# A change to a kernel

A Trainium2 kernel in raw Bass. Each change is traced through the code before it is run; then its result is given, and at the end why.

## The inputs

The reference program's inputs, by name, type and shape:

~~~text
x: float32 [2, 2048, 512]
cond_1024: float32 [2, 512]
L0_cond_Wx: float32 [512, 512]
L0_cond_Wh: float32 [512, 512]
L0_cond_b: float32 [512]
L0_ffn_w1: float32 [2048, 512]
L0_ffn_b1: float32 [2048]
L0_ffn_w2: float32 [512, 2048]
L0_ffn_b2: float32 [512]
~~~

## The kernel

This version passes the check below. Parts that the changes do not touch are left out, as marked.

~~~python
from contextlib import ExitStack
import concourse.bass as bass
from concourse import mybir
ALU = mybir.AluOpType
ACT = mybir.ActivationFunctionType
F32 = mybir.dt.float32
BF16 = mybir.dt.bfloat16
F16 = mybir.dt.float16
U16 = mybir.dt.uint16
I16 = mybir.dt.int16
# ... lines 11 to 16 stand in the diff
FT = F // P
COLS = P
CHUNKS = COLS // BATCH
STEPS = T // CHUNKS
SEAM = COLS - BATCH
GUESS = 20
FIXED = 12
assert FIXED % 4 == 0 and STEPS % 2 == 0
F16_BOUND = 60000.0
LEFT_OUT = 2.0 ** -11
WH_SCALE = 256.0
SEAM_TOL = 2.0 ** -17
GTOK = 512
NTOK = BATCH * T
GROUPS = NTOK // GTOK
SLOTS_PER_GROUP = GTOK // COLS
FIRST_GROUP = (STEPS - GUESS) // SLOTS_PER_GROUP
assert FIRST_GROUP * SLOTS_PER_GROUP == STEPS - GUESS == FIXED
X_ORDER = tuple((i + FIRST_GROUP) % GROUPS for i in range(GROUPS))
HALF = GTOK // 2
# ... lines 37 to 43 left out
KEPT, SPILL = 4, 3
LAST = 4
# ... lines 46 to 62 stand in the diff
EPS = 1e-8
ROUND = 1.5 * 2.0 ** 23
ACT_MAX = 255.0
W_MIN, W_MAX = -128.0, 127.0
LOWEST = -1.0e30
BITS_UNIT = 2.0 ** -24
HQ_RING = 8
OWN = (0, 4, 8, 12)
# ... lines 71 to 81 stand in the diff
            return ctx.enter_context(nc.sbuf_tensor(name, shape, dt))
        def sem(name):
            return ctx.enter_context(nc.semaphore(name))
# ... lines 85 to 87 left out
        def part(at, words, dtype=F32):
            area = arena[:, at:at + words]
            return area if dtype == F32 else area.bitcast(dtype)
        xw_words = STEPS * KT * COLS
# ... lines 92 to 97 left out
        states = states_flat.rearrange("p (s k c) -> p s k c", k=KT, c=COLS)
# ... lines 99 to 102 left out
        fixed = fixed_flat.rearrange("p (s k c) -> p s k c", k=KT, c=COLS)
# ... lines 104 to 106 left out
        after_fixed = work + fixed_words
        wh_sb = part(after_fixed, 2048).rearrange("p (k n) -> p k n", k=KT)
        wh_high = part(after_fixed + 2048, 1024, F16).rearrange("p (k n) -> p k n", k=KT)
        guess = part(after_fixed + 3072, 512, F16).rearrange("p (a k c) -> p a k c", a=2, k=KT)
# ... lines 111 to 116 stand in the diff
        keep_flat = part(keep_at, KEPT * keep_words)
        keep = keep_flat.rearrange("p (g f t) -> p g f t", g=KEPT, f=FT)
# ... lines 119 to 126 stand in the diff
        last_keep = part(0, last_tiles * GTOK).rearrange("p (f t) -> p f t", f=last_tiles)
        xb = part(last_tiles * GTOK, KT * GTOK).rearrange("p (k t) -> p k t", k=KT)
# ... lines 129 to 132 left out
        w1t = w1_words[:, :].bitcast(F16).rearrange("p (k f) -> p k f", k=KT)
# ... lines 134 to 145 left out
        id32 = sb("id32", [P, P], F32)
        ones = sb("ones", [1, P], F32)
        b_sb = sb("b_sb", [P, KT], F32)
        b1_sb = sb("b1_sb", [P, FT], F32)
        b2_sb = sb("b2_sb", [P, KT], F32)
        w1_absmax = sb("w1_absmax", [P, FT], F32)
        w1_scale = sb("w1_scale", [P, FT], F32)
# ... lines 153 to 156 left out
        slot_max = sb("slot_max", [P, 2 + STEPS], F32)
        seam_max = sb("seam_max", [P, 3], F32)
        wh_max = sb("wh_max", [P, 1], F32)
# ... lines 160 to 168 stand in the diff
        s_hid_inv = sb("s_hid_inv", [P, 1], F32)
        s1 = sb("s1", [P, FT], F32)
        s1_inv = sb("s1_inv", [P, FT], F32)
        s1_bits = sb("s1_bits", [P, FT], F32)
        late_max = sb("late_max", [P, FT - LATE], F32)
        hid_parts = sb("hid_parts", [P, SCALED_PAIRS + FT - LATE], F32)
        bq1 = sb("bq1", [P, FT], F32)
        t1 = sb("t1", [P, FT], F32)
        scale1 = sb("scale1", [P, FT], F32)
        bias1 = sb("bias1", [P, FT], F32)
        s2 = sb("s2", [P, KT], F32)
        s2_inv = sb("s2_inv", [P, KT], F32)
        s2_bits = sb("s2_bits", [P, KT], F32)
        bq2 = sb("bq2", [P, KT], F32)
        t2 = sb("t2", [P, KT], F32)
        bank = ctx.enter_context(nc.psum_tensor("bank", [P, 8, 512], F32))
# ... lines 185 to 189 left out
        b12_in = sem("b12_in")
# ... lines 191 to 208 left out
        kept_10 = sem("kept_10")
# ... lines 210 to 214 left out
        guess_z = sem("guess_z")
        guess_ready = sem("guess_ready")
# ... lines 217 to 222 stand in the diff
        error_ready = sem("error_ready")
        error_link = sem("error_link")
        fixed_copied = sem("fixed_copied")
        seams_moved = sem("seams_moved")
        stat_link = sem("stat_link")
        stat_ready = sem("stat_ready")
        stat_turned = sem("stat_turned")
        row_ready = sem("row_ready")
# ... lines 231 to 242 stand in the diff
        acc_seen = sem("acc_seen")
        acc_kept = sem("acc_kept")
# ... lines 245 to 252 left out
        sums_scale_ready = sem("sums_scale_ready")
# ... lines 254 to 266 left out
        xT_v = xT.rearrange("(k p) (g t) -> g p k t", p=P, t=GTOK)
        yT_v = yT.rearrange("(k p) (g t) -> g k p t", p=P, t=GTOK)
# ... lines 269 to 280 stand in the diff
        def wx_part(c, r):
            return wx_sb[:, 2 * c:2 * c + 2, r * HALF:(r + 1) * HALF]
# ... lines 283 to 298 left out
        def _(sp):
# ... lines 300 to 333 left out
            sp.wait_ge(w1_turned, 16 * FT)
            sp.wait_ge(w_in_free, 2 + 2 * KT)
# ... lines 336 to 338 left out
            piece = keep_words // QUARTERS
# ... lines 340 to 346 stand in the diff
                    nc.sync.dma_start(spill[s, :, n * piece:(n + 1) * piece],
                                      keep_flat[:, at:at + piece]).then_inc(spilled[n], 16)
            def fetch(s, quarters):
                sp.wait_ge(relu_ready, (s + 1) * (PAIRS - len(OWN)))
                sp.wait_ge(own_ready, (s + 1) * len(OWN))
                for n in quarters:
                    sp.wait_ge(spilled[n], 16 * SPILL)
                    if s > 0:
                        sp.wait_ge(fetched[n], 16 * s)
# ... lines 356 to 414 left out
        def _(pe):
# ... lines 416 to 455 left out
            def products(n, at, state):
# ... lines 457 to 461 left out
                for j in range(KT):
# ... lines 463 to 468 left out
                    mm.then_inc(z_ready, 1)
            def main_pass(first):
                with pe.Fori(0, STEPS // 2) as half:
                    s = half * 2
                    for par in range(2):
                        if par == 1:
                            pe.wait_ge(kept_10, 2 * (GROUPS - 1))
# ... lines 476 to 486 stand in the diff
                for j, k in ((0, 0), (1, 0), (0, 1), (1, 1), (2, 0), (3, 0)):
                    add(j, k)
                pe.wait_ge(error_ready, 2 * t)
                for j, k in ((0, 2), (0, 3), (1, 2), (1, 3)):
                    mm = add(j, k)
                mm.then_inc(fixed_z, 1)
                for j, k in ((2, 1), (2, 2), (2, 3), (3, 1), (3, 2), (3, 3)):
                    mm = add(j, k)
                mm.then_inc(fixed_z, 1)
# ... lines 496 to 566 left out
            p7(i, n + 2)
# ... lines 568 to 583 stand in the diff
            pe.wait_ge(small_in, 32)
# ... lines 585 to 635 stand in the diff
                pe.wait_ge(q_ready, turn + KT)
                first_products(turn, q[:, turn - 4])
            pe.wait_ge(q_ready, LAST_TURN + KT)
# ... lines 639 to 642 left out
            pe.wait_ge(acc_kept, all_kept - 1)
# ... lines 644 to 694 left out
        def _(act):
# ... lines 696 to 798 left out
            def exact_tanh(n, src, dst):
                for j in range(KT):
                    act.wait_ge(sum_ready, n * KT + j + 1)
                    nc.scalar.activation(dst(j), src(j), ACT.Tanh).then_inc(state_ready, 1)
            def early_steps(first):
                with act.Fori(0, FIXED // 2) as half:
                    s = half * 2
                    for par in range(2):
                        exact_tanh(first + s + par, lambda j: fixed[:, s + par, j, :],
                                   lambda j: states[:, s + par + 1, j, :])
            def late_step(first, s, par):
# ... lines 810 to 829 stand in the diff
                for par in range(2):
                    late_step(0, half * 2 + par, par)
            act.wait_ge(w2_turned, 16 * KT)
            with act.Fori(covered // 2, STEPS // 2 - 1) as half:
# ... lines 834 to 846 stand in the diff
                with act.Fori(FIXED // 2, STEPS // 2) as half:
                    for par in range(2):
# ... lines 849 to 872 stand in the diff
                        act.wait_ge(kept_seen, (turn - 2) * PAIRS + pair + 1)
                    if staged and pair % (PAIRS // QUARTERS) == 0:
                        act.wait_ge(spilled[pair * QUARTERS // PAIRS], (staged[-1] + 1) * 16)
# ... lines 876 to 920 left out
        def _(dve):
            def linked(ins, link, value):
# ... lines 923 to 928 stand in the diff
                par = g % 2
                dve.wait_ge(w_landed[par], g * 8 + (16 - 8 * par))
                src = w_in[:, par, :].rearrange("p (a d) -> p a d", a=n)
                cols = slice(first, first + n)
                linked(nc.vector.tensor_reduce(absmax[:, cols], src, AX_X, ALU.max,
                                               apply_absolute_value=True), w_link, g * W_LINKS + 1)
# ... lines 935 to 1021 left out
            def add_early(n, at, s):
                for j in range(KT):
                    dve.wait_ge(z_ready, n * KT + j + 1)
                    nc.vector.tensor_tensor(fixed[:, s, j, :], bank[:, at + j, 0:COLS], xw[:, s, j, :],
                                            ALU.add).then_inc(sum_ready, 1)
            def add_late(n, at, s):
                for j in range(KT):
                    z = bank[:, at + j, 0:COLS]
                    dve.wait_ge(z_ready, n * KT + j + 1)
                    nc.vector.tensor_tensor(z, z, xw[:, s, j, :], ALU.add).then_inc(sum_ready, 1)
# ... lines 1032 to 1046 stand in the diff
                        largest_of(first + s + par, s + par)
# ... lines 1048 to 1115 stand in the diff
                                            states[:, STEPS, lo:hi, :], AX_XY, ALU.max)
                    linked(nc.vector.tensor_tensor(seam_diff[:, lo:hi, 0:SEAM],
# ... lines 1118 to 1122 left out
                           stat_link, base + 2 * i + 2)
                dve.wait_ge(state_ready, done - 1)
# ... lines 1125 to 1135 stand in the diff
                if tokens(g) < FIRST_GROUP:
                    group = fixed_flat[:, at:at + KT * GTOK]
# ... lines 1138 to 1195 stand in the diff
                    out = q_ints[:, Q_SLOT[TURNS[turn]], k, :].rearrange("p (s c) -> p s c", c=COLS)
                    last = nc.vector.tensor_scalar(out, states_of[:, k], s_in_inv[:, :], 0.0,
                                                   ALU.mult, ALU.max)
                last.then_inc(q_ready, 1)
            for turn in range(1, AHEAD):
                quantise(turn)
            columns = 0
            for turn, g in enumerate(TURNS):
# ... lines 1204 to 1210 stand in the diff
                                            ALU.max).then_inc(kept_seen, 1)
                    columns += 1
            for f, width in ((LATE, 2), (LATE + 2, 2), (LATE + 4, 2), (LATE + 6, 1), (LATE + 7, 1)):
                if f == FT - 2:
                    dve.wait_ge(half_ready, 1)
                else:
                    dve.wait_ge(acc_ready, (GROUPS - 1) * PAIRS + f // 2 + 1)
                last = nc.vector.tensor_reduce(late_max[:, f - LATE:f - LATE + width],
# ... lines 1219 to 1264 left out
            def hidden_group(g, source, fetches=None):
                for f in OWN:
# ... lines 1267 to 1270 left out
                    if fetches is not None:
                        dve.wait_ge(fetched[f * QUARTERS // FT], fetches * 16)
# ... lines 1273 to 1276 left out
            for f in OWN[:2]:
                hidden_pair(0, f, keep[:, 0, f:f + 2, :])
# ... lines 1279 to 1286 stand in the diff
            for f in OWN[2:]:
                hidden_pair(0, f, keep[:, 0, f:f + 2, :])
# ... lines 1289 to 1325 left out
~~~

## The check

Each version is built for the chip and then run in the instruction-level simulator with its race detector on. The run must end, and the outputs must be finite and agree with the reference within bounds. A version can fail by a data race, a semaphore race, a deadlock, NaN or inf, wrong values, a read of memory that it has not written, or a refusal by the build. The simulator fills memory that was never written with NaN and refuses most reads of bytes that still belong to an earlier tile.

## Change 1, to the kernel above

~~~diff
--- before.py
+++ after.py
@@ -11,6 +11,7 @@
 I32 = mybir.dt.int32
 AX_X = mybir.AxisListType.X
 AX_XY = mybir.AxisListType.XY
+AX_XYZ = mybir.AxisListType.XYZ
 P = 128
 BATCH, T, D, F = 2, 2048, 512, 2048
 KT = D // P
@@ -46,17 +47,29 @@
 HELD = (8, 9, 10, 11)
 PLACE = {0: 0, 1: 1, 2: 2, 3: 3, 5: 0, 6: 1, 7: 2}
 SPILLED = (5, 6, 7)
-TURNS = (5, 6, 7, 3, 0, 1, 2, LAST)
+TURNS = (1, 5, 6, 7, 3, 0, 2, LAST)
+TOKENS = (5, 3, 6, 4, 7, 0, 1, 2)
 def tokens(g):
-    return (g + FIRST_GROUP) % GROUPS
-STORED_AT = {5: 0, 6: 3, 7: 0, 3: 3, 0: 0, 1: 1, 2: 2}
-Q_SLOT = (0, 1, 2, 3, 6, 5, 4, 7)
+    return TOKENS[g]
+STORED_AT = {1: 1, 5: 0, 6: 3, 7: 0, 3: 3, 0: 0, 2: 2}
+Q_SLOT = {5: 5, 6: 4, 7: 7, 3: 0, 0: 1, 2: 2, LAST: 6}
 AHEAD = 2
 assert GROUPS == KEPT + SPILL + 1
 QUARTERS = 4
 PAIRS = FT // 2
 LAST_TURN = GROUPS - 1
-UNCHECKED = 2
+UNCHECKED = 14
+UNCHECKED_KEPT = 10
+FIRST_BANK = (0, 1, 2, 3, 0, 1, 6, 4, 5, 2, 3, 0, 1, 6, 4, 5)
+SCALE_ROW_BANK, SCALE_BANK = 0, 1
+ROW_BANK, COUNT_BANK = 7, 7
+BESIDE_FIX = {5: (0, 3), 6: (3, 6), 7: (6, 9), 8: (9, 12), 9: (12, 15), 10: (15, 16),
+              11: (16, 19), 12: (19, 22)}
+def holder_of(i):
+    before = [e for e in range(i) if FIRST_BANK[e] == FIRST_BANK[i]]
+    return before[-1] if before else None
+def first_tile(i):
+    return (i + 2) % FT
 ACC_RING = 4
 LATE = HELD[0]
 SCALED_PAIRS = (GROUPS - 1) * PAIRS + LATE // 2
@@ -71,11 +84,10 @@
 Y_RING = KT
 TOGETHER = 3
 IDLE_START = 7
-IDLE_STATES = (5, 2, 1)
 IDLE_HIDDEN = (4, 1, 3)
 IDLE_BANK = 7
 SPARE_BANK, HIDDEN_BANK = 4, 5
-STAT_LINKS = 6
+SEAM_LINKS = 4
 def rnn_ffn_program(nc, xT, h0T, wx, wh, bT, w1, b1T, w2, b2T, ident, yT):
     with ExitStack() as ctx:
         def sb(name, shape, dt):
@@ -111,6 +123,9 @@
         error = guess
         idle_in = part(after_fixed + 3584, GTOK // 2, BF16)
         seam_diff = part(after_fixed + 3584, 512).rearrange("p (k c) -> p k c", k=KT)
+        error_first = part(after_fixed + 3584, GTOK // 2, F16).rearrange("p (k c) -> p k c", k=KT)
+        def error_of(t):
+            return error_first if t == 0 else error[:, t % 2]
         keep_words = FT * GTOK
         keep_at = xw_words + D - keep_words
         assert keep_at + KEPT * keep_words == work + keep_words
@@ -119,8 +134,10 @@
         rings = work + keep_words
         hidden = part(rings, HQ_RING * GTOK // 2, U16).rearrange("p (r t) -> p r t", r=HQ_RING)
         hq = part(rings, HQ_RING * GTOK // 2, F16).rearrange("p (r t) -> p r t", r=HQ_RING)
-        q_first_ints = part(rings, KT * GTOK // 2, U16).rearrange("p (k t) -> p k t", k=KT)
-        q_first = part(rings, KT * GTOK // 2, F16).rearrange("p (k t) -> p k t", k=KT)
+        first_at = xw_words + D
+        assert first_at == keep_at + STORED_AT[TURNS[0]] * keep_words
+        q_first_ints = part(first_at, KT * GTOK // 2, U16).rearrange("p (k t) -> p k t", k=KT)
+        q_first = part(first_at, KT * GTOK // 2, F16).rearrange("p (k t) -> p k t", k=KT)
         u_own = part(rings + HQ_RING * GTOK // 2, GTOK, I16).rearrange(
             "p (r t) -> p r t", r=2)
         last_tiles = FT - len(HELD)
@@ -160,9 +177,10 @@
         error_max = sb("error_max", [P, 1], F32)
         stat = sb("stat", [P, 1], F32)
         stat_row = sb("stat_row", [1, 1], F32)
-        seam_over = sb("seam_over", [P, 3], F32)
+        seam_over = sb("seam_over", [P, 4], F32)
+        guess_row = sb("guess_row", [1, 1], F32)
         ones_col = sb("ones_col", [P, 1], F32)
-        redo_flag = sb("redo_flag", [1, 1], I32)
+        redo_flag = sb("redo_flag", [1, 2], I32)
         s_in = sb("s_in", [P, 1], F32)
         s_in_inv = sb("s_in_inv", [P, 1], F32)
         s_hid = sb("s_hid", [P, 1], F32)
@@ -217,6 +235,7 @@
         z_ready = sem("z_ready")
         sum_ready = sem("sum_ready")
         state_ready = sem("state_ready")
+        fix_bits_set = sem("fix_bits_set")
         fixed_laid = sem("fixed_laid")
         fixed_z = sem("fixed_z")
         fixed_ready = sem("fixed_ready")
@@ -231,12 +250,18 @@
         stat_spread = sem("stat_spread")
         seams_judged = sem("seams_judged")
         seams_counted = sem("seams_counted")
+        row_known = sem("row_known")
+        row_spread = sem("row_spread")
+        again_link = sem("again_link")
         q_again = sem("q_again")
+        scales_again = sem("scales_again")
         made_again = sem("made_again")
+        kept_again = sem("kept_again")
         flag_ready = sem("flag_ready")
         flag_seen = sem("flag_seen")
         repair_begun = sem("repair_begun")
         sc_link = sem("sc_link")
+        first_kept = sem("first_kept")
         q_ready = sem("q_ready")
         acc_ready = sem("acc_ready")
         half_ready = sem("half_ready")
@@ -269,12 +294,14 @@
         xTk_v = xT.rearrange("(k p) (g t) -> g k p t", p=P, t=GTOK)
         w1_v = w1.rearrange("(i a p) d -> i p a d", a=4, p=P)
         w2_v = w2.rearrange("(i p) f -> i p f", p=P)
-        def load_flag(engine):
-            return engine.value_load(redo_flag[:, :], min_val=0, max_val=P)
-        def while_seams_differ(engine, flag, repair, then=lambda: None):
-            with engine.If(flag != 0):
+        def seams_flag(engine):
+            return engine.value_load(redo_flag[:, 0:1], min_val=0, max_val=P)
+        def redo_wanted(engine):
+            return engine.value_load(redo_flag[:, 1:2], min_val=0, max_val=P)
+        def while_seams_differ(engine, redo, repair, then):
+            with engine.If(redo != 0):
                 with engine.Fori(1, CHUNKS) as r:
-                    again = load_flag(engine)
+                    again = seams_flag(engine)
                     with engine.If(again != 0):
                         repair(r)
                 then()
@@ -340,7 +367,7 @@
             per = PAIRS // QUARTERS
             for s, g in enumerate(SPILLED):
                 for n in range(QUARTERS):
-                    sp.wait_ge(acc_kept, ACC_RING + s * PAIRS + (n + 1) * per)
+                    sp.wait_ge(acc_kept, ACC_RING + TURNS.index(g) * PAIRS + (n + 1) * per)
                     if s > 0:
                         sp.wait_ge(spilled[n], 16 * s)
                     at = STORED_AT[g] * keep_words + n * piece
@@ -476,11 +503,12 @@
                             pe.wait_ge(added_01, GROUPS - 1)
                         products(first + s + par, 4 - 4 * par, lambda k: states[:, s + par, k, :])
             def fix_step(t):
-                at, par = 4 * (t % 2), (t - 1) % 2
                 def add(j, k):
-                    return nc.tensor.matmul(bank[:, at + j, BATCH:COLS],
+                    at = 4 + 2 * (t % 2) + j // 2
+                    first = (j % 2) * COLS
+                    return nc.tensor.matmul(bank[:, at, first + BATCH:first + COLS],
                                             wh_high[:, k, j * P:(j + 1) * P],
-                                            error[:, par, k, 0:SEAM], start=False,
+                                            error_of(t - 1)[:, k, 0:SEAM], start=False,
                                             stop=(k == KT - 1), skip_group_check=True)
                 pe.wait_ge(fixed_laid, t)
                 pe.wait_ge(error_ready, 2 * t - 1)
@@ -568,16 +596,16 @@
             p2(i, n + 3)
             p4(i, n + 4)
             p3(i, n + 5)
-            def spread_stat(n, meanwhile=lambda: None):
+            def turn_stat(n, at):
                 pe.wait_ge(stat_ready, n + 1)
-                nc.tensor.transpose(bank[0:1, 0, 0:P], stat[:, :], id32[:, :]).then_inc(stat_turned, 1)
-                meanwhile()
-                pe.wait_ge(row_ready, n + 1)
-                nc.tensor.matmul(bank[:, 1, 0:1], ones[:, :], stat_row[:, :], start=True,
+                nc.tensor.transpose(bank[0:1, at, 0:P], stat[:, :], id32[:, :]).then_inc(stat_turned, 1)
+            def spread_guess():
+                pe.wait_ge(row_ready, 1)
+                nc.tensor.matmul(bank[:, SCALE_BANK, 0:1], ones[:, :], guess_row[:, :], start=True,
                                  stop=True).then_inc(stat_spread, 1)
             def count_seams(n, width):
                 pe.wait_ge(seams_judged, n + 1)
-                nc.tensor.matmul(bank[0:1, 2, 0:width], ones_col[:, :], seam_over[:, 0:width],
+                nc.tensor.matmul(bank[0:1, COUNT_BANK, 0:width], ones_col[:, :], seam_over[:, 0:width],
                                  start=True, stop=True).then_inc(seams_counted, 1)
             pe.wait_ge(wh_in, 16)
             pe.wait_ge(h0_in, 16)
@@ -585,51 +613,89 @@
             pe.wait_ge(ones_set, 2)
             pe.wait_ge(state_ready, KT)
             main_pass(0)
-            for t in range(1, FIXED + 1):
-                fix_step(t)
             pe.wait_ge(w2_turned, 16 * KT)
             def keep_going(n, at=IDLE_BANK):
                 idle_products(n, at, w1t[:, 0, 0:P], w1t[:, 0, 0:GTOK])
-            pe.wait_ge(fixed_ready, 2 * (FIXED - 1))
-            keep_going(IDLE_STATES[0])
-            spread_stat(0, lambda: keep_going(IDLE_STATES[1]))
-            keep_going(IDLE_STATES[2])
-            count_seams(0, 3)
-            def first_pair(states_in, pair, made, by_k=False, last=False):
-                tiles = [(f, k) for f in (2 * pair, 2 * pair + 1) for k in range(KT)]
-                if by_k:
-                    tiles.sort(key=lambda t: t[1])
-                for f, k in tiles:
-                    if by_k and f == 0:
-                        pe.wait_ge(q_ready, k + 1)
-                    mm = nc.tensor.matmul(bank[:, f % 8, :], w1t[:, k, f * P:(f + 1) * P],
-                                          states_in[:, k, :], start=(k == 0), stop=(k == KT - 1))
-                    if last and f == FT - 2 and k == KT - 1:
+            for at in range(4, 8):
+                bits = nc.tensor.matmul(bank[:, at, 0:2 * COLS], w1t[:, 0, 0:P],
+                                        w1t[:, 0, 0:2 * COLS], start=True, stop=True)
+            bits.then_inc(fix_bits_set, 1)
+            def first_product(f, k, states_in, at):
+                return nc.tensor.matmul(bank[:, at, :], w1t[:, k, f * P:(f + 1) * P],
+                                        states_in[:, k, :], start=(k == 0), stop=(k == KT - 1))
+            def unchecked_product(n, made):
+                i, k = n // KT, n % KT
+                mm = first_product(first_tile(i), k, q_first, FIRST_BANK[i])
+                if i % 2 == 1 and k == KT - 1:
+                    mm.then_inc(made, 1)
+            def wait_tile_kept(i):
+                if i % 2 == 0:
+                    pe.wait_ge(first_kept, i // 2 + 1)
+                else:
+                    pe.wait_ge(acc_kept, ACC_RING + i // 2 + 1)
+            def unchecked_products(first, end):
+                for n in range(first, end):
+                    if n < KT:
+                        pe.wait_ge(q_ready, n + 1)
+                    if n % KT == 0 and holder_of(n // KT) is not None:
+                        wait_tile_kept(holder_of(n // KT))
+                    unchecked_product(n, acc_ready)
+            fix_step(1)
+            turn_stat(0, SCALE_ROW_BANK)
+            fix_step(2)
+            spread_guess()
+            for t in range(3, FIXED + 1):
+                fix_step(t)
+                if t in BESIDE_FIX:
+                    unchecked_products(*BESIDE_FIX[t])
+            pe.wait_ge(fixed_ready, 2 * FIXED)
+            unchecked_products(BESIDE_FIX[FIXED][1], 9 * KT)
+            turn_stat(1, ROW_BANK)
+            unchecked_products(9 * KT, 12 * KT)
+            count_seams(0, 4)
+            unchecked_products(12 * KT, UNCHECKED * KT)
+            def first_pair(states_in, pair, last=False):
+                for f in (2 * pair, 2 * pair + 1):
+                    for k in range(KT):
+                        mm = first_product(f, k, states_in, f % 8)
+                    if last and f == FT - 2:
                         mm.then_inc(half_ready, 1)
-                mm.then_inc(made, 1)
-            def first_products(turn, states_in, done=0, last=False):
-                for pair in range(done, PAIRS):
+                mm.then_inc(acc_ready, 1)
+            def first_products(turn, states_in, last=False):
+                for pair in range(PAIRS):
                     pe.wait_ge(acc_kept, turn * PAIRS + pair + 1)
-                    first_pair(states_in, pair, acc_ready, last=last)
-            for pair in range(UNCHECKED):
-                first_pair(q_first, pair, acc_ready, by_k=(pair == 0))
+                    first_pair(states_in, pair, last=last)
             pe.wait_ge(flag_ready, 1)
             def repair(r):
+                pe.wait_ge(acc_kept, ACC_RING + UNCHECKED_KEPT // 2)
                 pe.wait_ge(seams_moved, r)
                 pe.sem_inc(repair_begun, 1)
                 main_pass(r * STEPS)
-                spread_stat(r)
+                turn_stat(r + 1, ROW_BANK)
                 count_seams(r, 2)
                 pe.wait_ge(flag_ready, r + 1)
                 pe.sem_inc(flag_seen, 1)
             def first_again():
+                pe.wait_ge(row_known, 1)
+                nc.tensor.matmul(bank[:, SCALE_BANK, 0:1], ones[:, :], stat_row[:, :], start=True,
+                                 stop=True).then_inc(row_spread, 1)
                 pe.wait_ge(q_again, KT)
-                for pair in range(UNCHECKED):
-                    first_pair(q_first, pair, made_again)
-            while_seams_differ(pe, load_flag(pe), repair,
-                               first_again)
-            first_products(0, q_first, done=UNCHECKED)
-            for turn in range(1, 4):
+                for n in range(UNCHECKED * KT):
+                    if n % KT == 0 and holder_of(n // KT) is not None:
+                        pe.wait_ge(kept_again, holder_of(n // KT) // 2 + 1)
+                    unchecked_product(n, made_again)
+            while_seams_differ(pe, redo_wanted(pe), repair, first_again)
+            unchecked_products(UNCHECKED * KT, FT * KT)
+            pe.wait_ge(q_ready, 1 + KT)
+            for pair in range(PAIRS):
+                if pair < 4:
+                    for at in (2 * pair, 2 * pair + 1):
+                        if at in FIRST_BANK:
+                            wait_tile_kept(max(i for i in range(FT) if FIRST_BANK[i] == at))
+                else:
+                    pe.wait_ge(acc_kept, PAIRS + pair + 1)
+                first_pair(q[:, Q_SLOT[TURNS[1]]], pair)
+            for turn in range(2, 4):
                 pe.wait_ge(q_ready, turn + KT)
                 first_products(turn, q[:, Q_SLOT[TURNS[turn]]])
             with pe.Fori(4, GROUPS - 1) as turn:
@@ -810,20 +876,26 @@
                 exact_tanh(first + s, lambda j: bank[:, 4 - 4 * par + j, 0:COLS],
                            lambda j: states[:, s + 1, j, :])
             def lay_fixed(t):
-                at = 4 * (t % 2)
                 if t > 2:
                     act.wait_ge(fixed_ready, 2 * (t - 2))
-                else:
-                    act.wait_ge(state_ready, (STEPS - 2 + t) * KT + KT)
-                nc.scalar.activation(bank[:, at:at + KT, 0:COLS], fixed[:, t - 1], ACT.Identity,
-                                     scale=WH_SCALE).then_inc(fixed_laid, 1)
+                at = 4 + 2 * (t % 2)
+                laid = bank[:, at:at + 2, 0:2 * COLS].rearrange("p a (k c) -> p a k c", k=2)
+                nc.scalar.activation(laid, fixed[:, t - 1].rearrange("p (a k) c -> p a k c", a=2),
+                                     ACT.Identity, scale=WH_SCALE).then_inc(fixed_laid, 1)
             def fix_tanh(t):
-                at = 4 * (t % 2)
                 for a in range(2):
+                    at = 4 + 2 * (t % 2) + a
                     act.wait_ge(fixed_z, 2 * (t - 1) + a + 1)
                     nc.scalar.activation(fixed[:, t - 1, 2 * a:2 * a + 2, :],
-                                         bank[:, at + 2 * a:at + 2 * a + 2, 0:COLS], ACT.Tanh,
+                                         bank[:, at, 0:2 * COLS].rearrange("p (k c) -> p k c", k=2),
+                                         ACT.Tanh,
                                          scale=1.0 / WH_SCALE).then_inc(fixed_ready, 1)
+            def keep_tile(out, f, at, cols=slice(0, GTOK)):
+                return nc.scalar.activation(out[:, cols], bank[:, at, cols], ACT.Identity,
+                                            bias=bq1[:, f:f + 1], scale=s1_bits[:, f:f + 1])
+            def keep_first(i, cols=slice(0, GTOK)):
+                f = first_tile(i)
+                return keep_tile(keep[:, STORED_AT[TURNS[0]], f, :], f, FIRST_BANK[i], cols)
             early_steps(0)
             covered = X_ORDER[2] * SLOTS_PER_GROUP
             with act.Fori(FIXED // 2, covered // 2) as half:
@@ -834,13 +906,30 @@
                 for par in range(2):
                     late_step(0, half * 2 + par, par)
             late_step(0, STEPS - 2, 0)
+            late_step(0, STEPS - 1, 1)
+            act.wait_ge(fix_bits_set, 1)
             lay_fixed(1)
-            late_step(0, STEPS - 1, 1)
             lay_fixed(2)
+            def first_pairs_kept(first, end):
+                for pair in range(first, end):
+                    act.wait_ge(acc_ready, pair + 1)
+                    if pair == UNCHECKED_KEPT // 2 - 1:
+                        act.wait_ge(error_ready, 2 * FIXED + 2)
+                    keep_first(2 * pair).then_inc(first_kept, 1)
+                    keep_first(2 * pair + 1).then_inc(acc_kept, 1)
             for t in range(1, FIXED + 1):
                 fix_tanh(t)
                 if t + 2 <= FIXED:
                     lay_fixed(t + 2)
+                if t == FIXED - 3:
+                    act.wait_ge(sums_scale_ready, 1)
+                    act.wait_ge(acc_ready, 1)
+                    keep_first(0, slice(0, HALF))
+                elif t == FIXED - 2:
+                    keep_first(0, slice(HALF, GTOK)).then_inc(first_kept, 1)
+                elif t == FIXED - 1:
+                    keep_first(1).then_inc(acc_kept, 1)
+            first_pairs_kept(1, UNCHECKED_KEPT // 2)
             act.wait_ge(flag_ready, 1)
             def repair(r):
                 early_steps(r * STEPS)
@@ -849,24 +938,31 @@
                         late_step(r * STEPS, half * 2 + par, par)
                 act.wait_ge(flag_ready, r + 1)
                 act.sem_inc(flag_seen, 1)
-            while_seams_differ(act, load_flag(act), repair,
-                               lambda: act.wait_ge(made_again, UNCHECKED))
+            def kept_once_more():
+                act.wait_ge(scales_again, 1)
+                for pair in range(UNCHECKED_KEPT // 2):
+                    act.wait_ge(made_again, pair + 1)
+                    keep_first(2 * pair)
+                    keep_first(2 * pair + 1).then_inc(kept_again, 1)
+                act.wait_ge(made_again, UNCHECKED // 2)
+            while_seams_differ(act, redo_wanted(act), repair, kept_once_more)
+            first_pairs_kept(UNCHECKED_KEPT // 2, PAIRS)
             def keep_pair(out, f, first_kept=None):
                 for e in range(2):
-                    kept = nc.scalar.activation(out[:, e, :], bank[:, (f + e) % 8, :], ACT.Identity,
-                                                bias=bq1[:, f + e:f + e + 1],
-                                                scale=s1_bits[:, f + e:f + e + 1])
+                    kept = keep_tile(out[:, e, :], f + e, (f + e) % 8)
                     if e == 0 and first_kept is not None:
                         kept.then_inc(first_kept, 1)
                 kept.then_inc(acc_kept, 1)
-            act.wait_ge(sums_scale_ready, 1)
             for turn, g in enumerate(TURNS[:-1]):
+                if turn == 0:
+                    continue
                 at = STORED_AT[g]
-                staged = [s for s, h in enumerate(SPILLED) if STORED_AT[h] == at and s < turn]
-                if at in (1, 2):
-                    act.wait_ge(q_ready, KT + GROUPS - 3 + at)
-                if turn == 1:
-                    act.wait_ge(q_ready, KT + SPILL - 1)
+                staged = [s for s, h in enumerate(SPILLED)
+                          if STORED_AT[h] == at and TURNS.index(h) < turn]
+                if at == 2:
+                    act.wait_ge(q_ready, KT + GROUPS - 1)
+                if turn == 2:
+                    act.wait_ge(q_ready, KT + SPILL)
                 for pair in range(PAIRS):
                     act.wait_ge(acc_ready, turn * PAIRS + pair + 1)
                     if turn >= 2:
@@ -923,6 +1019,7 @@
                 ins.then_inc(link, 1)
                 dve.wait_ge(link, value)
             nc.vector.memset(idle_in, 0.0).then_inc(idle_set, 1)
+            nc.vector.memset(seam_over[:, 3:4], 0.0)
             dve.sem_inc(w_in_free, 2)
             W_LINKS = 6
             def begin_integers(g, scales, inverses, absmax, first, n):
@@ -1032,15 +1129,14 @@
             def largest_of(n, s):
                 dve.wait_ge(state_ready, n * KT + KT)
                 nc.vector.tensor_reduce(slot_max[:, bass.ds(s, 1)], states[:, s, :, :], AX_XY, ALU.max)
-            def early_steps(first, largest):
+            def early_steps(first):
                 with dve.Fori(0, FIXED // 2) as half:
                     s = half * 2
                     for par in range(2):
                         add_early(first + s + par, 4 - 4 * par, s + par)
-                        if largest:
-                            largest_of(first + s + par, s + par)
-            def late_steps(first):
-                with dve.Fori(FIXED // 2, STEPS // 2) as half:
+                        largest_of(first + s + par, s + par)
+            def late_steps(first, until):
+                with dve.Fori(FIXED // 2, until // 2) as half:
                     s = half * 2
                     for par in range(2):
                         add_late(first + s + par, 4 - 4 * par, s + par)
@@ -1048,68 +1144,53 @@
             def first_errors():
                 for a in range(2):
                     dve.wait_ge(state_ready, STEPS * KT + 2 * a + 2)
-                    nc.vector.tensor_tensor(error[:, 0, 2 * a:2 * a + 2, 0:SEAM],
+                    nc.vector.tensor_tensor(error_first[:, 2 * a:2 * a + 2, 0:SEAM],
                                             states[:, STEPS, 2 * a:2 * a + 2, 0:SEAM],
                                             states[:, 0, 2 * a:2 * a + 2, BATCH:COLS],
                                             ALU.subtract).then_inc(error_ready, 1)
-                dve.wait_ge(error_ready, 2)
-                linked(nc.vector.tensor_reduce(error_max[:, :], error[:, 0, :, 0:SEAM], AX_XY, ALU.max,
-                                               apply_absolute_value=True), error_link, 1)
-                nc.vector.tensor_scalar(seam_max[:, 1:2], error_max[:, :], LEFT_OUT, None, ALU.mult)
+            def largest_first_error():
+                linked(nc.vector.tensor_reduce(error_max[:, :], error_first[:, :, 0:SEAM], AX_XY,
+                                               ALU.max, apply_absolute_value=True), error_link, 3)
+                nc.vector.tensor_scalar(seam_max[:, 1:2], error_max[:, :], LEFT_OUT, None,
+                                        ALU.mult).then_inc(error_link, 1)
+            def largest_unfixed():
+                linked(nc.vector.tensor_reduce(slot_max[:, STEPS - 1:STEPS],
+                                               states[:, STEPS - 1:STEPS + 1, :, :], AX_XYZ,
+                                               ALU.max), error_link, 1)
+                nc.vector.tensor_reduce(stat[:, :], slot_max[:, 1:STEPS], AX_X,
+                                        ALU.max).then_inc(stat_ready, 1)
             def fix_pair(t, a):
                 dve.wait_ge(fixed_ready, 2 * (t - 1) + a + 1)
                 nc.vector.tensor_tensor(error[:, t % 2, 2 * a:2 * a + 2, 0:SEAM],
-                                        fixed[:, t - 1, 2 * a:2 * a + 2, BATCH:COLS],
+                                        fixed[:, t - 1, 2 * a:2 * a + 2, 0:SEAM],
                                         states[:, t, 2 * a:2 * a + 2, BATCH:COLS],
                                         ALU.subtract).then_inc(error_ready, 1)
-            def fixes():
-                first_errors()
-                for t in range(1, FIXED):
-                    for a in range(2):
-                        fix_pair(t, a)
-                    nc.vector.tensor_reduce(slot_max[:, t:t + 1], fixed[:, t - 1, :, :], AX_XY, ALU.max)
-                    if t == 1:
-                        nc.vector.tensor_reduce(slot_max[:, STEPS:STEPS + 1], states[:, STEPS, :, :],
-                                                AX_XY, ALU.max)
-                for a in range(2):
-                    if a == 0:
-                        fix_pair(FIXED, a)
-                    else:
-                        dve.wait_ge(fixed_ready, 2 * FIXED)
-                    slot = (FIXED, STEPS + 1)[a]
-                    nc.vector.tensor_reduce(slot_max[:, slot:slot + 1],
-                                            fixed[:, FIXED - 1, 2 * a:2 * a + 2, :], AX_XY,
-                                            ALU.max).then_inc(error_link, 1)
-            def last_seam():
-                dve.wait_ge(error_ready, 2 * FIXED + 2)
-                nc.vector.tensor_reduce(seam_max[:, 2:3], error[:, FIXED % 2, :, 0:SEAM], AX_XY,
-                                        ALU.max, apply_absolute_value=True).then_inc(error_link, 1)
-            dve.wait_ge(kept_10, 2 * (GROUPS - 1))
-            early_steps(0, False)
-            late_steps(0)
-            fixes()
-            def largest_state():
-                nc.vector.tensor_reduce(stat[:, :], slot_max[:, 1:STEPS + 2], AX_X,
+            def largest_fixed(t):
+                return nc.vector.tensor_reduce(slot_max[:, t:t + 1], fixed[:, t - 1, :, :], AX_XY,
+                                               ALU.max)
+            def largest_state(until):
+                nc.vector.tensor_reduce(stat[:, :], slot_max[:, 1:until], AX_X,
                                         ALU.max).then_inc(stat_ready, 1)
             def judge_seams(width):
                 nc.vector.tensor_scalar(seam_over[:, 0:width], seam_max[:, 0:width], SEAM_TOL, None,
                                         ALU.is_gt).then_inc(seams_judged, 1)
             def largest_row(n):
                 dve.wait_ge(stat_turned, n + 1)
-                nc.vector.tensor_reduce(stat_row[:, :], bank[0:1, 0, 0:P], AX_X,
+                return nc.vector.tensor_reduce(stat_row[:, :], bank[0:1, ROW_BANK, 0:P], AX_X, ALU.max)
+            def largest_guess():
+                dve.wait_ge(stat_turned, 1)
+                nc.vector.tensor_reduce(guess_row[:, :], bank[0:1, SCALE_ROW_BANK, 0:P], AX_X,
                                         ALU.max).then_inc(row_ready, 1)
-            def state_scale(n):
-                dve.wait_ge(stat_spread, n + 1)
-                linked(nc.vector.tensor_scalar(s_in[:, :], bank[:, 1, 0:1], EPS, 1.0 / ACT_MAX,
-                                               ALU.max, ALU.mult), stat_link, n * STAT_LINKS + 1)
-                linked(nc.vector.reciprocal(s_in_inv[:, :], s_in[:, :]), stat_link,
-                       n * STAT_LINKS + 2)
+            def state_scale(link, done):
+                linked(nc.vector.tensor_scalar(s_in[:, :], bank[:, SCALE_BANK, 0:1], EPS,
+                                               1.0 / ACT_MAX, ALU.max, ALU.mult), link, done + 1)
+                linked(nc.vector.reciprocal(s_in_inv[:, :], s_in[:, :]), link, done + 2)
             def raise_flag(n, width):
                 dve.wait_ge(seams_counted, n + 1)
-                nc.vector.tensor_reduce(redo_flag[:, :], bank[0:1, 2, 0:width], AX_X,
-                                        ALU.max).then_inc(flag_ready, 1)
+                return nc.vector.tensor_reduce(redo_flag[:, 0:1], bank[0:1, COUNT_BANK, 0:width], AX_X,
+                                               ALU.max)
             def check_seams(r):
-                base = r * STAT_LINKS - 4
+                base = (r - 1) * SEAM_LINKS + 3
                 done = (r + 1) * (STEPS * KT) + KT
                 def largest(lo, hi, i):
                     nc.vector.tensor_reduce(slot_max[:, STEPS + i:STEPS + i + 1],
@@ -1125,11 +1206,10 @@
                 largest(0, KT - 1, 0)
                 dve.wait_ge(state_ready, done)
                 largest(KT - 1, KT, 1)
-                largest_state()
+                largest_state(STEPS + 2)
+                largest_row(r + 1)
                 judge_seams(2)
-                largest_row(r)
-                state_scale(r)
-                raise_flag(r, 2)
+                raise_flag(r, 2).then_inc(flag_ready, 1)
                 dve.wait_ge(flag_ready, r + 1)
             def group_states(g):
                 at = tokens(g) * (KT * GTOK)
@@ -1138,58 +1218,117 @@
                 else:
                     group = states_flat[:, at + D:at + D + KT * GTOK]
                 return group.rearrange("p (s k c) -> p k s c", k=KT, c=COLS)
-            def quantise_first(ready):
-                for k in range(KT):
-                    nc.vector.tensor_scalar(
-                        q_first_ints[:, k, :].rearrange("p (s c) -> p s c", c=COLS),
-                        group_states(TURNS[0])[:, k], s_in_inv[:, :], 0.0, ALU.mult,
-                        ALU.max).then_inc(ready, 1)
-            dve.wait_ge(error_link, 3)
-            largest_state()
+            def quantise_first(k, ready):
+                nc.vector.tensor_scalar(
+                    q_first_ints[:, k, :].rearrange("p (s c) -> p s c", c=COLS),
+                    group_states(TURNS[0])[:, k], s_in_inv[:, :], 0.0, ALU.mult,
+                    ALU.max).then_inc(ready, 1)
+            def scale_of_sums(chain):
+                chain(nc.vector.tensor_scalar(s1[:, :], w1_scale[:, :], s_in[:, :], None, ALU.mult))
+                chain(nc.vector.reciprocal(s1_inv[:, :], s1[:, :]))
+            def bits_of_sums(chain):
+                chain(nc.vector.tensor_scalar(s1_bits[:, :], s1[:, :], 1.0 / BITS_UNIT, None,
+                                              ALU.mult))
+            def bias_steps(chain, b, s_inv, t):
+                chain(nc.vector.tensor_tensor(t[:, :], b[:, :], s_inv[:, :], ALU.mult))
+                chain(nc.vector.tensor_scalar(t[:, :], t[:, :], ROUND, None, ALU.add))
+                chain(nc.vector.tensor_scalar(t[:, :], t[:, :], ROUND, None, ALU.subtract))
+            def quantised_bias(chain, bq, b, s, t):
+                chain(nc.vector.tensor_tensor(t[:, :], t[:, :], s[:, :], ALU.mult))
+                chain(nc.vector.tensor_tensor(t[:, :], t[:, :], b[:, :], ALU.subtract))
+                chain(nc.vector.tensor_tensor(bq[:, :], b[:, :], t[:, :], ALU.add))
+            count = [0]
+            def chain(ins):
+                count[0] += 1
+                linked(ins, sc_link, count[0])
+            def beside_step(t):
+                if t == 1:
+                    largest_guess()
+                    largest_fixed(1)
+                elif t == 2:
+                    dve.wait_ge(stat_spread, 1)
+                    state_scale(stat_link, 0)
+                    quantise_first(0, q_ready)
+                elif t == 3:
+                    quantise_first(1, q_ready)
+                    quantise_first(2, q_ready)
+                elif t == 4:
+                    quantise_first(3, q_ready)
+                    scale_of_sums(chain)
+                elif t == 5:
+                    bits_of_sums(chain)
+                    bias_steps(chain, b1_sb, s1_inv, t1)
+                elif t == 6:
+                    quantised_bias(chain, bq1, b1_sb, s1, t1)
+                    dve.sem_inc(sums_scale_ready, 1)
+                else:
+                    largest_fixed(t - 5)
+            dve.wait_ge(b12_in, 32)
+            dve.wait_ge(kept_10, 2 * (GROUPS - 1))
+            early_steps(0)
+            late_steps(0, STEPS - 2)
+            add_late(STEPS - 2, 4, STEPS - 2)
+            largest_of(STEPS - 2, STEPS - 2)
+            add_late(STEPS - 1, 0, STEPS - 1)
+            first_errors()
+            largest_unfixed()
+            for t in range(1, FIXED):
+                for a in range(2):
+                    fix_pair(t, a)
+                beside_step(t)
+            fix_pair(FIXED, 0)
             fix_pair(FIXED, 1)
-            largest_row(0)
-            last_seam()
-            dve.wait_ge(error_link, 4)
+            for t in range(FIXED - 5, FIXED):
+                largest_fixed(t)
+            for a, slot in ((0, FIXED), (1, STEPS)):
+                last = nc.vector.tensor_reduce(slot_max[:, slot:slot + 1],
+                                               fixed[:, FIXED - 1, 2 * a:2 * a + 2, :], AX_XY, ALU.max)
+            linked(last, error_link, 2)
+            largest_state(STEPS + 1)
+            largest_first_error()
+            dve.wait_ge(error_ready, 2 * FIXED + 2)
+            linked(nc.vector.tensor_reduce(seam_max[:, 2:3], error[:, FIXED % 2, :, 0:SEAM], AX_XY,
+                                           ALU.max, apply_absolute_value=True), error_link, 5)
+            linked(largest_row(1), stat_link, 3)
+            nc.vector.tensor_tensor(seam_over[0:1, 3:4], stat_row[:, :], guess_row[:, :],
+                                    ALU.not_equal)
             judge_seams(3)
-            state_scale(0)
             raise_flag(0, 3)
-            quantise_first(q_ready)
+            nc.vector.tensor_reduce(redo_flag[:, 1:2], bank[0:1, COUNT_BANK, 0:4], AX_X,
+                                    ALU.max).then_inc(flag_ready, 1)
             dve.wait_ge(flag_ready, 1)
             def repair(r):
                 nc.vector.tensor_copy(states[:, 0, :, BATCH:COLS],
                                       states[:, STEPS, :, 0:SEAM]).then_inc(seams_moved, 1)
                 dve.wait_ge(seams_moved, r)
                 dve.sem_inc(repair_begun, 1)
-                early_steps(r * STEPS, True)
-                late_steps(r * STEPS)
+                early_steps(r * STEPS)
+                late_steps(r * STEPS, STEPS)
                 nc.vector.tensor_copy(fixed[:, :, :, :], states[:, 1:FIXED + 1, :, :]).then_inc(
                     fixed_copied, 1)
                 dve.wait_ge(fixed_copied, r)
                 check_seams(r)
                 dve.sem_inc(flag_seen, 1)
-            while_seams_differ(dve, load_flag(dve), repair, lambda: quantise_first(q_again))
-            dve.wait_ge(b12_in, 32)
-            count = [0]
-            def chain(ins):
-                count[0] += 1
-                linked(ins, sc_link, count[0])
-            def bias_steps(b, s_inv, t):
-                chain(nc.vector.tensor_tensor(t[:, :], b[:, :], s_inv[:, :], ALU.mult))
-                chain(nc.vector.tensor_scalar(t[:, :], t[:, :], ROUND, None, ALU.add))
-                chain(nc.vector.tensor_scalar(t[:, :], t[:, :], ROUND, None, ALU.subtract))
-            def quantised_bias(bq, b, s, t):
-                chain(nc.vector.tensor_tensor(t[:, :], t[:, :], s[:, :], ALU.mult))
-                chain(nc.vector.tensor_tensor(t[:, :], t[:, :], b[:, :], ALU.subtract))
-                chain(nc.vector.tensor_tensor(bq[:, :], b[:, :], t[:, :], ALU.add))
-            def early_scales():
-                chain(nc.vector.tensor_scalar(s1[:, :], w1_scale[:, :], s_in[:, :], None, ALU.mult))
-                chain(nc.vector.reciprocal(s1_inv[:, :], s1[:, :]))
-                chain(nc.vector.tensor_scalar(s1_bits[:, :], s1[:, :], 1.0 / BITS_UNIT, None,
-                                              ALU.mult))
-                bias_steps(b1_sb, s1_inv, t1)
-                quantised_bias(bq1, b1_sb, s1, t1)
-                dve.sem_inc(sums_scale_ready, 1)
-            early_scales()
+            def scaled_again():
+                again = [0]
+                def chain_again(ins):
+                    again[0] += 1
+                    linked(ins, again_link, again[0])
+                dve.sem_inc(row_known, 1)
+                dve.wait_ge(acc_ready, UNCHECKED // 2)
+                dve.wait_ge(acc_kept, ACC_RING + UNCHECKED_KEPT // 2)
+                dve.wait_ge(row_spread, 1)
+                state_scale(again_link, 0)
+                again[0] = 2
+                for k in range(KT):
+                    quantise_first(k, q_again)
+                scale_of_sums(chain_again)
+                bits_of_sums(chain_again)
+                bias_steps(chain_again, b1_sb, s1_inv, t1)
+                quantised_bias(chain_again, bq1, b1_sb, s1, t1)
+                dve.sem_inc(scales_again, 1)
+                dve.wait_ge(kept_again, UNCHECKED_KEPT // 2)
+            while_seams_differ(dve, redo_wanted(dve), repair, scaled_again)
             def quantise(turn):
                 states_of = group_states(TURNS[turn])
                 for k in range(KT):
@@ -1204,7 +1343,7 @@
                 if turn + AHEAD < GROUPS:
                     quantise(turn + AHEAD)
                 for pair in range(LATE // 2 if g == LAST else PAIRS):
-                    f = 2 * pair
+                    f = first_tile(2 * pair) if turn == 0 else 2 * pair
                     dve.wait_ge(acc_kept, ACC_RING + turn * PAIRS + pair + 1)
                     source = last_pair(f) if g == LAST else keep[:, STORED_AT[g], f:f + 2, :]
                     nc.vector.tensor_reduce(hid_parts[:, columns:columns + 1], source, AX_XY,
@@ -1279,8 +1418,8 @@
             chain(nc.vector.tensor_scalar(s2[:, :], w2_scale[:, :], s_hid[:, :], None, ALU.mult))
             chain(nc.vector.reciprocal(s2_inv[:, :], s2[:, :]))
             chain(nc.vector.tensor_scalar(s2_bits[:, :], s2[:, :], 1.0 / BITS_UNIT, None, ALU.mult))
-            bias_steps(b2_sb, s2_inv, t2)
-            quantised_bias(bq2, b2_sb, s2, t2)
+            bias_steps(chain, b2_sb, s2_inv, t2)
+            quantised_bias(chain, bq2, b2_sb, s2, t2)
             chain(nc.vector.tensor_scalar(scale1[:, :], s1_bits[:, :], s_hid_inv[:, :], None, ALU.mult))
             chain(nc.vector.tensor_scalar(bias1[:, :], bq1[:, :], s_hid_inv[:, :], None, ALU.mult))
             dve.sem_inc(scales2_ready, 1)
~~~

### Trace

1. The diff in order.
- Constants: `TURNS` starts with group 1, `TOKENS` maps groups to token blocks, `UNCHECKED = 14` tiles, `UNCHECKED_KEPT = 10`, and `FIRST_BANK`, `BESIDE_FIX`, `holder_of` and `first_tile` are new.
- Buffers: `error_first` is at after_fixed+3584, `q_first` moves to `first_at`, `redo_flag` becomes [1,2], and `seam_over` gets 4 columns.
- Semaphores: `fix_bits_set`, `row_known`, `row_spread`, `again_link`, `scales_again`, `kept_again`, `first_kept`.
- SP: the spill waits use `TURNS.index(g)`.
- PE: `fix_step` uses banks 4-7, unchecked products run beside it, and there is a new redo path.
- ACT: `lay_fixed` and `fix_tanh` layouts, `keep_first`, `kept_once_more`.
- DVE: first errors, `fix_pair` operands, a guessed scale, `scaled_again`, and the tile order of turn 0.

2. Fix banks. `at = 4 + 2*(t%2) + j//2`: t=1 uses 6,7; t=2 uses 4,5; t=12 uses 4,5. Are the written bits set before `start=False`? Four matmuls with `start=True` cover columns 0:256 of banks 4-7, and ACT waits `fix_bits_set` before laying. The Trainium skill's PSUM page says ACT writes leave the bits alone, so each later matmul adds. The last main-pass step (par 1) is in banks 0-3, clear of these. Closed.

3. Guessed scale. The transpose goes to bank 0 after `stat_ready` 1, which follows the last tanh. `spread_guess` fills bank 1 after `row_ready`. Tile 0 (bank 0) waits `q_ready` 1, issued after the links of `state_scale`. Both banks are free by then.

4. Does `q_first` destroy live states? `first_at` is states slot 1; its 1024 words are slots 1 and 2. `quantise_first(0)` comes after both `fix_pair(2, a)` on DVE. Group 1 is `tokens` 3, slots 13-16, and is not overwritten. Tile f of the kept group sits in slot f+1: i=0 writes slot 3, i=8,9 write slots 11,12 behind `error_ready` 26, and i=14,15 write slots 1,2 only after all sixteen tiles are made. Closed.

5. Beside the fixes: n=16 (i=4, bank 0) waits `first_kept` 1, raised by ACT after t=10; n=20 (i=5, bank 1) waits `acc_kept` ACC_RING+1, raised after t=11. PE has issued steps 10 and 11 by then. Bank 6 is entered only after `fixed_ready` 24. No cycle.

6. Later turns. ACT turn 2 (group 6, slot 3 over `fixed`) waits `q_ready` 7, so groups 5, 6, 7 are quantised. Turn 6 (slot 2) waits 11, meaning all are. SP for group 5 waits 4+8+2. PE turns 4, 5, 6 read q slots 0, 1, 2, which `Q_SLOT` gives to groups 3, 0, 2. These agree.

7. `fix_pair` now reads `fixed[:, t - 1, 2 * a:2 * a + 2, 0:SEAM]` minus `states[:, t, ..., BATCH:COLS]`. With COLS=128, BATCH=2, SEAM=126, error column 0 should belong to chunk column 2, since `fix_step` adds error 0:SEAM into columns BATCH:COLS. Now it is fixed column 0 minus guessed column 2: two different chunks. The shapes agree, so the build accepts it. The difference of unrelated tanh states does not decay. `first_errors` is legitimately shifted, because it compares the end of one chunk with the start of the next.

8. Do these wrong values reach the output? `seam_max[:, 2:3]` takes the largest of error 12, far above 2^-17, so columns 0 and 1 of `redo_flag` are both non-zero. All three engines enter `while_seams_differ`. `repair(1)` moves `states[:, STEPS]` into slot 0, runs a whole exact pass, and copies states 1..12 over `fixed`. The pass needs nothing from the bad `fixed` or `error`. So the wrong fix is replaced; the verdict depends on whether the redo path is sound.

9. Redo counters. `turn_stat(r+1)` waits `stat_ready` r+2: two earlier increments plus one, reachable. `base = (r-1)*4+3` follows `stat_link` 3. `count_seams(r)` waits `seams_judged` r+1. PE waits for the five kept pairs before reusing banks. `flag_ready` reaches 2. The repair pass ends without a cycle.

10. `first_again`. DVE raises `row_known`, PE spreads into bank 1, DVE scales and quantises, then raises `scales_again`. PE remakes tiles 0-13. Waits for a holder: i=4→`kept_again` 1, i=5→1, i=9 (holder 2)→2, i=10 (3)→2, i=11 (4)→3, i=12 (5)→3, i=13 (holder 6)→4. ACT keeps again pair by pair, up to tiles 8,9, raising `kept_again` to 5. No deadlock.

11. What comes after? `unchecked_products(UNCHECKED * KT, FT * KT)` makes tiles 14 and 15. Tile 14 uses bank 4, holder 7, whose second keep is in pair 3; `kept_again` 4 covers it. Tile 15 uses bank 5, holder 8. The wait is `wait_tile_kept(8)`: `first_kept` >= 5. That count was reached by the first keep, before the flag. The second `keep_first(8)` reads bank 5 on ACT and inside the branch is signalled only by `kept_again` 5, which PE never awaits; only DVE awaits it. Does anything else order them? PE's next wait, `q_ready` 1+KT, stands after these products. DVE's `kept_again` wait passes nothing to PE before tile 15. So ACT's read of bank 5 and PE's write of bank 5 are unordered, though eight matmuls usually separate them. The Trainium skill says a TensorE write and a ScalarE read of one bank and quadrant at once collide.

12. Weighing. The column mistake is certain, yet its numbers are repaired; it makes every run take the redo branch. There bank 5 is written for tile 15 with no order against the second keep of tile 8. A race detector that judges by ordering should report this. Wrong values come second, if the repair were not exact; a pass remains possible if only real overlap counts. The forecast is a data race on PSUM bank 5.

Verdict before the run: it fails with a data race (chance of passing: 17 in 100).

### Result

The version failed with a data race.

~~~text
PsumBankConflict: PSUM bank conflict (core 0): PE WRITE(bank) and the earlier Activation READ(bank) both use PSUM bank 5, partitions 0-31, and nothing orders them: the earlier instruction is Activation instruction #437 and engine PE is only synchronized with Activation instructions through #436.
Prior Instruction I-3334 : ACT Activation wait:S[made_again]>=5 out=[dt.float32@arena_set+22016:[[44032, 128], [1, 512]]] in=[dt.float32@bank_set+2560:[[4096, 128], [1, 512]], dt.float32@bq1_set+10:[[16, 128], [1, 1]], dt.float32@s1_bits_set+10:[[16, 128], [1, 1]], 0] func=ActivationFunctionType.Identity 
Current Instruction I-1768 :  PE Matmult wait:S[first_kept]>=5 out=[dt.float32@bank_set+2560:[[4096, 128], [1, 512]]] in=[dt.float16@arena_set+33792:[[88064, 128], [1, 512]], dt.float16@w1_words_set+128:[[8192, 128], [1, 128]]] start_tensor_calc=True stop_tensor_calc=False tile_size=(128, 128) tile_position=(0, 0) 
~~~

## Trying a fix

Step 11 found it: ACT #437 (`I-3334`, `made_again` >= 5) keeps tile 8 again; PE's `I-1768` (`first_kept` >= 5) writes tile 15 to bank 5. PE needs `kept_again` 5 inside `first_again`. Step 7's column slip forced this branch and is mended too.

~~~diff
--- before.py
+++ after.py
@@ -685,4 +685,5 @@
                         pe.wait_ge(kept_again, holder_of(n // KT) // 2 + 1)
                     unchecked_product(n, made_again)
+                pe.wait_ge(kept_again, UNCHECKED_KEPT // 2)
             while_seams_differ(pe, redo_wanted(pe), repair, first_again)
             unchecked_products(UNCHECKED * KT, FT * KT)
@@ -1163,5 +1164,5 @@
                 dve.wait_ge(fixed_ready, 2 * (t - 1) + a + 1)
                 nc.vector.tensor_tensor(error[:, t % 2, 2 * a:2 * a + 2, 0:SEAM],
-                                        fixed[:, t - 1, 2 * a:2 * a + 2, 0:SEAM],
+                                        fixed[:, t - 1, 2 * a:2 * a + 2, BATCH:COLS],
                                         states[:, t, 2 * a:2 * a + 2, BATCH:COLS],
                                         ALU.subtract).then_inc(error_ready, 1)
~~~

`kept_again` 5 follows both second keeps of tiles 8 and 9, so tile 15 becomes ordered. ACT needs only `made_again` 5 for it, already raised by PE, hence no cycle. Matching columns should let the seams converge and leave the redo branch unused. A fault in later turns, which no run has reached, is the main risk; the traced counts there agree. Chance of passing: 88 in 100.

The patched version passed the check.

The pass is that of the two patched hunks together (not run on a chip). "forced this branch" is an inference: the message shows the branch entered, not which flag term opened it, and whether the patched run entered it was not printed. If it did not, the added wait never ran, and the second hunk alone would have kept the race out of the run. By the code the wait cures the race. It also holds tile 14, which needs only `kept_again` 4. The wait cannot simply move to just before tile 15: that tile is made after the branch, and `kept_again` stays at 0 when the branch is skipped, so PE would wait for ever.

## Why change 1 failed

The rule comes from the message: two engines may not use one PSUM bank and partitions with nothing ordering them. A count reached by a first round orders nothing in a second. Before the change the redo branch remade tiles without keeping them, so ACT read none of the remade tiles there, and each tile's single keeping was counted by `acc_kept`.

On a chip, the Trainium skill's PSUM page says a TensorE write and a ScalarE read overlapping in one bank and quadrant raise an error and may return wrong data. Tiles 13 and 14, eight matmuls, lie between, so whether they would overlap is not run.

The trace in hindsight. The forecast was right. Step 11 decided it, naming tile 15, holder 8, bank 5 and the stale `first_kept` >= 5, exactly the printed pair. The recounts of holders and counts in steps 5, 6, 9 and 10 hold. Step 4's "is not overwritten" is too broad for slots 13-16: `q_first` and the keeps before the flag spare them, but by step 4's own slot rule the keeps of i=10 to 13 write them after the flag, when group 1 has been quantised for the last time.

Steps 7, 8 and 12 infer that the redo branch opens on every run because `fix_pair` subtracts columns of different chunks; the message shows the branch was entered, not which flag term opened it. The patched version changes those columns and adds the wait together, so its pass does not separate the two. The doubt in step 12, whether order alone is judged, is settled: "nothing orders them".

To carry over. When a branch repeats work on PSUM banks under new semaphores, check that the code after it does not guard bank reuse only with counts already reached by the first round.
